# Issuing the reloads of the split weight pieces from DRAM into W: the queue that carries them and the semaphores around them

A Trainium2 kernel in raw Bass, reviewed for correctness before it was run.

## The reference

~~~python
import numpy as np
import jax
import jax.numpy as jnp
def _softmax(x, axis=-1):
    return jax.nn.softmax(x, axis=axis)
def _gelu(x):
    return jax.nn.gelu(x, approximate=True)
def _silu(x):
    return jax.nn.silu(x)
def _sigmoid(x):
    return jax.nn.sigmoid(x)
def _layernorm(x, axis=-1, eps=1e-05):
    m = jnp.mean(x, axis=axis, keepdims=True)
    v = jnp.var(x, axis=axis, keepdims=True)
    return (x - m) / jnp.sqrt(v + eps)
def _scatter_add(tgt, idx, src, axis=0):
    return tgt.at[idx].add(src)
def _segment_sum(src, seg, n):
    return jax.ops.segment_sum(src, seg, n)
kernel_name = 'mk_flamingo_gated_d1_seqx_r2_4f3292'
def setup_inputs(seed: int=0):
    np.random.seed(seed)
    _w = jnp.asarray
    def _rec_inputs():
        import jax
        import jax.numpy as jnp
        _rk = jax.random.key(seed)
        x = 0.0001212 + 1 * jax.random.normal(jax.random.fold_in(_rk, 1), (4, 1024, 1024), jnp.float32)
        _lenS = 1024 - jax.random.randint(jax.random.fold_in(_rk, 7), (4,), 0, max(1, 1024 // 4) + 1, jnp.int32)
        _lenS2 = 1024 - jax.random.randint(jax.random.fold_in(_rk, 8), (4,), 0, max(1, 1024 // 4) + 1, jnp.int32)
        _ctx_2048P = jax.random.normal(jax.random.fold_in(_rk, 11), (4, 16, 1024), jnp.float32)
        _ctx_2048c = jax.random.dirichlet(jax.random.fold_in(_rk, 511), 0.3 * jnp.ones((16,), jnp.float32), (4, 1024))
        _ctx_2048t = jnp.einsum('bsk,bkd->bsd', _ctx_2048c, _ctx_2048P)
        _ctx_2048t = _ctx_2048t * jax.lax.rsqrt(jnp.mean(jnp.square(_ctx_2048t)) + 1e-12) * 0.953939
        ctx_2048 = 0.000173663 + 1.0001 * (_ctx_2048t + 0.3 * jax.random.normal(jax.random.fold_in(_rk, 611), (4, 1024, 1024), jnp.float32))
        _g = jax.random.normal(jax.random.fold_in(_rk, 9001), (2, 1), jnp.float32)
        _g = jnp.sign(_g) * jnp.maximum(jnp.abs(_g), 1.0) + (_g == 0) * 1.0
        g_xattn = _g[0]
        g_ffn = _g[1]
        return (x, ctx_2048, g_xattn, g_ffn)
    x, ctx_2048, g_xattn, g_ffn = _rec_inputs()
    def _L0_xattn_setup():
        import jax, jax.numpy as jnp
        import numpy as np
        B_DIM, T_DIM, C_DIM = (16, 512, 1024)
        def _wkv(w, u, k, v):
            Bn, Tn, Cn = k.shape
            NEG_INF = jnp.float32(-1e+38)
            def step(carry, kv_t):
                p, q, o = carry
                kt, vt = kv_t
                no = jnp.maximum(o, u + kt)
                A = jnp.exp(o - no)
                E = jnp.exp(u + kt - no)
                y = (A * p + E * vt) / (A * q + E)
                no2 = jnp.maximum(w + o, kt)
                A2 = jnp.exp(w + o - no2)
                E2 = jnp.exp(kt - no2)
                return ((A2 * p + E2 * vt, A2 * q + E2, no2), y)
            init = (jnp.zeros((Bn, Cn), k.dtype), jnp.zeros((Bn, Cn), k.dtype), jnp.full((Bn, Cn), NEG_INF, k.dtype))
            kT = jnp.moveaxis(k, 1, 0)
            vT = jnp.moveaxis(v, 1, 0)
            _, yT = jax.lax.scan(step, init, (kT, vT))
            return jnp.moveaxis(yT, 0, 1)
        key = jax.random.key(seed)
        k1, k2, k3, k4 = jax.random.split(key, 4)
        w = -jnp.exp(jax.random.normal(k1, (C_DIM,), jnp.float32))
        u = jax.random.normal(k2, (C_DIM,), jnp.float32)
        k = jax.random.normal(k3, (B_DIM, T_DIM, C_DIM), jnp.float32)
        v = jax.random.normal(k4, (B_DIM, T_DIM, C_DIM), jnp.float32)
        return {'B': B_DIM, 'T': T_DIM, 'C': C_DIM, 'w': w, 'u': u, 'k': k, 'v': v}
    _L0_xattn_all = _L0_xattn_setup()
    _L0_xattn_in = {k: v for k, v in _L0_xattn_all.items() if k in ('w', 'u')}
    del _L0_xattn_all
    def _L0_ffn_setup():
        import jax, jax.numpy as jnp
        import numpy as np
        key = jax.random.key(seed)
        k1, k2, k3, k4, k5 = jax.random.split(key, 5)
        B, L, H, N = (2, 1024, 1024, 4096)
        x = jax.random.normal(k1, (B, L, H), dtype=jnp.float32)
        W0 = jax.random.normal(k2, (N, H), dtype=jnp.float32) * (1.0 / np.sqrt(H))
        bias0 = jax.random.normal(k3, (N,), dtype=jnp.float32) * 0.02
        W1 = jax.random.normal(k4, (H, N), dtype=jnp.float32) * (1.0 / np.sqrt(N))
        bias1 = jax.random.normal(k5, (H,), dtype=jnp.float32) * 0.02
        return {'x': x, 'W0': W0, 'bias0': bias0, 'W1': W1, 'bias1': bias1}
    _L0_ffn_all = _L0_ffn_setup()
    _L0_ffn_in = {k: v for k, v in _L0_ffn_all.items() if k in ('W0', 'bias0', 'W1', 'bias1')}
    del _L0_ffn_all
    return {'x': x, 'ctx_2048': ctx_2048, 'g_xattn': g_xattn, 'g_ffn': g_ffn, 'L0_xattn_w': _L0_xattn_in['w'], 'L0_xattn_u': _L0_xattn_in['u'], 'L0_ffn_W0': _L0_ffn_in['W0'], 'L0_ffn_bias0': _L0_ffn_in['bias0'], 'L0_ffn_W1': _L0_ffn_in['W1'], 'L0_ffn_bias1': _L0_ffn_in['bias1']}
def reference(x, ctx_2048, g_xattn, g_ffn, L0_xattn_w, L0_xattn_u, L0_ffn_W0, L0_ffn_bias0, L0_ffn_W1, L0_ffn_bias1):
    import jax
    import jax.numpy as jnp
    def _L0_xattn_ref(B, T, C, w, u, k, v):
        import jax, jax.numpy as jnp
        import numpy as np
        B_DIM, T_DIM, C_DIM = (16, 512, 1024)
        def _wkv(w, u, k, v):
            Bn, Tn, Cn = k.shape
            NEG_INF = jnp.float32(-1e+38)
            def step(carry, kv_t):
                p, q, o = carry
                kt, vt = kv_t
                no = jnp.maximum(o, u + kt)
                A = jnp.exp(o - no)
                E = jnp.exp(u + kt - no)
                y = (A * p + E * vt) / (A * q + E)
                no2 = jnp.maximum(w + o, kt)
                A2 = jnp.exp(w + o - no2)
                E2 = jnp.exp(kt - no2)
                return ((A2 * p + E2 * vt, A2 * q + E2, no2), y)
            init = (jnp.zeros((Bn, Cn), k.dtype), jnp.zeros((Bn, Cn), k.dtype), jnp.full((Bn, Cn), NEG_INF, k.dtype))
            kT = jnp.moveaxis(k, 1, 0)
            vT = jnp.moveaxis(v, 1, 0)
            _, yT = jax.lax.scan(step, init, (kT, vT))
            return jnp.moveaxis(yT, 0, 1)
        return _wkv(w, u, k, v)
    def _L0_ffn_ref(x, W0, bias0, W1, bias1):
        import jax, jax.numpy as jnp
        import numpy as np
        B, L, H = x.shape
        X = x.reshape(-1, H).astype(jnp.float16)
        D = jnp.dot(X.astype(jnp.float32), W0.T) + bias0
        D = jax.nn.gelu(D, approximate=False).astype(jnp.float16)
        E = jnp.dot(D.astype(jnp.float32), W1.T) + bias1
        return E.astype(jnp.float16).reshape(B, L, H)
    x = x + jnp.tanh(g_xattn[0]) * _L0_xattn_ref(4, 1024, 1024, L0_xattn_w, L0_xattn_u, _layernorm(x, axis=-1), ctx_2048)
    x = x + jnp.tanh(g_ffn[0]) * _L0_ffn_ref(_layernorm(x, axis=-1), L0_ffn_W0, L0_ffn_bias0, L0_ffn_W1, L0_ffn_bias1)
    return x
_drawn_inputs = setup_inputs
def setup_inputs(seed=0):
    import zlib
    import numpy as np
    out = dict(_drawn_inputs(seed))
    spreads = {}
    factors = {'L0_ffn_bias0': 6.154, 'L0_ffn_bias1': 4.195}
    for name, (base, spread) in spreads.items():
        noise = np.random.default_rng([zlib.crc32(name.encode()), seed]).standard_normal(out[name].shape)
        drawn = base * np.exp(spread * noise) if base else spread * noise
        out[name] = jnp.asarray(drawn.astype(out[name].dtype))
    for name, factor in factors.items():
        out[name] = (out[name] * factor).astype(out[name].dtype)
    return out
~~~

## The kernel before

This version passed the check below.

~~~python
from contextlib import ExitStack
import numpy as np
import concourse.bass as bass
from concourse import mybir
ALU = mybir.AluOpType
ACT = mybir.ActivationFunctionType
F32 = mybir.dt.float32
F16 = mybir.dt.float16
P = 128
B, L, H, N = 4, 1024, 1024, 4096
CB = H // P
TILES = L // P
HALF = 512
HT = HALF // P
UNITS = 2 * CB
NB = N // P
Q = 4
STEPS = NB // Q
GROUPS1 = 2 * NB
GROUPS = GROUPS1 + 2 * CB
SLOTS = 4 * NB
BANKS = 3
RING1, RING2 = 5, 3
EPS = 1e-5
W_SCALE = 1024.0
U_MAX = 88.0
SEED = 1e-30
UNIT_SLOT = {}
LN1_SLOT = {}
LN2_SLOT = {}
def place_front():
    for i, k in enumerate((5, 6, 9, 12, 14, 17, 20, 22)):
        UNIT_SLOT[CB + i] = k
    for i, k in enumerate((37, 38, 41, 44, 46, 49, 52, 54, 64, 65, 68, 71, 73, 76, 79, 81)):
        UNIT_SLOT[UNITS + i] = k
    for i in range(HT):
        LN1_SLOT[HT + i] = 1 + i
        LN1_SLOT[2 * HT + i] = 33 + i
        LN1_SLOT[3 * HT + i] = 60 + i
        LN2_SLOT[HT + i] = (27 + i, 29 + i)
    for i in range(TILES):
        LN2_SLOT[TILES + i] = (88 + 2 * i, 90 + 2 * i)
    for i in range(HT):
        LN1_SLOT[2 * TILES + i] = 107 + i
    for b in (1, 2):
        at, n, T = SLOTS * b, UNITS * (b + 1), TILES * (b + 1)
        for i, k in enumerate((1, 4, 8, 12, 16, 20, 24, 28, 37, 40, 44, 48, 52, 56, 60, 64)):
            UNIT_SLOT[n + i] = at + k
        for i in range(HT):
            LN1_SLOT[T + HT + i] = at + 33 + i
            if b + 2 < B:
                LN1_SLOT[T + TILES + i] = at + 119 + i
        for i in range(TILES):
            LN2_SLOT[T + i] = (at + 72 + 6 * i, at + 75 + 6 * i)
place_front()
UNITS_AT = {k: [n for n in UNIT_SLOT if UNIT_SLOT[n] == k] for k in set(UNIT_SLOT.values())}
LN1_AT = {k: T for T, k in LN1_SLOT.items()}
X2T_AT = {k[0]: T for T, k in LN2_SLOT.items()}
X2_AT = {k[1]: T for T, k in LN2_SLOT.items()}
def group_of(b, k):
    if k < GROUPS1:
        return GROUPS * b + k
    return GROUPS * b + GROUPS1 + (k - GROUPS1) // Q if k % Q == Q - 1 else None
def ring_slot(g):
    if g < NB:
        return g % RING1, g // RING1
    slot = (g - NB) % RING2
    return slot, (g - NB) // RING2 + len(range(slot, NB, RING1))
def build(nc, x, xT, vT, g_xattn, g_ffn, w, u, wrow, w0, bias0, w1, bias1, out):
    x2_dram = nc.dram_tensor("x2_dram", (B, CB, P, 2, HALF), F32).ap()
    x2_view = x2_dram.rearrange("b (h c) p u t -> b c u p h t", h=2)
    parts_dram = nc.dram_tensor("parts_dram", (2 * STEPS, P, 2 * Q * 1024), F16).ap()
    with ExitStack() as ctx:
        def sb(name, shape, dt=F32):
            return ctx.enter_context(nc.sbuf_tensor(name, shape, dt))
        def ps(name, shape, dt=F32):
            return ctx.enter_context(nc.psum_tensor(name, shape, dt))
        def sem(name):
            return ctx.enter_context(nc.semaphore(name))
        def sems(name, n=2):
            return [sem(f"{name}{i}") for i in range(n)]
        ident, ident16 = sb("ident", [P, P]), sb("ident16", [P, P], F16)
        gates, tg = sb("gates", [P, 2]), sb("tg", [P, 2])
        power, negt = sb("power", [P, 1]), sb("negt", [P, TILES])
        w_u, wn, decay = sb("w_u", [P, 2, CB]), sb("wn", [P, CB]), sb("decay", [P, CB])
        wp, uu, bonus, shift = sb("wp", [P, CB]), sb("uu", [P, CB]), sb("bonus", [P, CB]), sb("shift", [P, CB])
        grow = sb("grow", [P, H])
        b0, b1 = sb("b0", [P, NB]), sb("b1", [P, CB])
        xin = sb("xin", [P, HT, H])
        stats, mv, rstd = sb("stats", [P, 2, 2, 6]), sb("mv", [P, 2, 2, 2]), sb("rstd", [P, 2, 2, 2])
        xh = sb("xh", [P, H], F16)
        V = sb("V", [P, 2, HALF])
        S = sb("S", [P, 2, 2, HALF + 1])
        state = sb("state", [P, UNITS, 2])
        X2 = sb("X2", [P, UNITS, HALF])
        XT = sb("XT", [P, CB, L], F16)
        DT = sb("DT", [P, NB, L], F16)
        stage = sb("stage", [P, RING2, 1024])
        W = sb("W", [P, 2, 2, Q, 1024], F16)
        e16 = sb("e16", [P, 2, HALF], F16)
        xo = sb("xo", [P, 2, L])
        ring = [stage[:, i, :] for i in range(RING2)] + [xo[:, i, :] for i in range(2)]
        acc = [ps(f"acc{i}", [P, HALF]) for i in range(BANKS)]
        front = [ps(f"front{i}", [P, 2, HALF]) for i in range(2)]
        back = ps("back", [P, CB, P], F16)
        s_const, s_pool0, s_dve0, s_act0 = (sem(f"s_{n}") for n in ("const", "pool0", "dve0", "act0"))
        x_landed, v_landed, xT_landed = sems("x_landed", HT), sems("v_landed"), sems("xT_landed", 4)
        x2_stored, xo_landed, out_stored = sems("x2_stored"), sems("xo_landed"), sems("out_stored")
        wst_landed, w_landed, w_stored = sems("wst_landed", RING1), sems("w_landed"), sems("w_stored")
        bn_done, mv_done, ve_done, rstd_done = (sems(n) for n in ("bn_done", "mv_done", "ve_done", "rstd_done"))
        xn_done, xn_ready, xh_ready = sem("xn_done"), sem("xn_ready"), sem("xh_ready")
        kt_done, e_ready, y_done, x2_done = (sem(n) for n in ("kt_done", "e_ready", "y_done", "x2_done"))
        seeded, ev_done, q_done, p_done, den_done, num_done, rec_done, begun, saved = (
            sem(n) for n in ("seeded", "ev_done", "q_done", "p_done", "den_done", "num_done", "rec_done", "begun",
                             "saved"))
        x2t_done, xt_done, xt_copied = sem("x2t_done"), sem("xt_done"), sem("xt_copied")
        hi_done, ws_done, lo_done = sem("hi_done"), sem("ws_done"), sem("lo_done")
        mm_done, acc_drained, out_added = sem("mm_done"), sem("acc_drained"), sem("out_added")
        block = ctx.enter_context(nc.Block())
        def unit_banks(n):
            if n < CB and n % 3 == 2:
                return acc[0][:, :], acc[1][:, :]
            pair = front[n % 3 if n < CB else n % 2]
            return pair[:, 0, :], pair[:, 1, :]
        def last_stage_of(b):
            return GROUPS * (b + 1)
        @block.sync
        def _(sp):
            def load_x(T):
                half, slot = T // HT, T % HT
                if half:
                    sp.wait_ge(kt_done, CB * half)
                sp.dma_start(xin[:, slot, :], x[T]).then_inc(x_landed[slot], 16)
            def load_v(n):
                if n >= 2:
                    sp.wait_ge(ev_done, n - 1)
                sp.dma_start(V[:, n % 2, :], vT[n // UNITS, n % UNITS]).then_inc(v_landed[n % 2], 16)
            def load_xT(n):
                b, i = divmod(n, UNITS)
                if n >= 4:
                    sp.wait_ge(x2_done, n - 3)
                if b:
                    sp.wait_ge(x2t_done, TILES * (b - 1) + HT * (i // CB + 1))
                    sp.wait_ge(x2_stored[(b - 1) % 2], 16 * CB * ((b - 1) // 2 + 1))
                sp.dma_start(X2[:, i, :], xT[b, i]).then_inc(xT_landed[n % 4], 16)
            def store_x2(n):
                b, i = divmod(n, UNITS)
                sp.wait_ge(x2_done, n + 1)
                sp.dma_start(x2_dram[b, i // 2], X2[:, i - 1:i + 1, :]).then_inc(x2_stored[b % 2], 16)
            def load_piece(g):
                slot, n = ring_slot(g)
                if n:
                    sp.wait_ge(lo_done, NB if g < NB + RING2 and g >= NB else g - (RING1 if g < NB else RING2) + 1)
                src = w0[g] if g < NB else w1[g - NB]
                sp.dma_start(ring[slot], src).then_inc(wst_landed[slot], 16)
            def store_piece(g):
                s = g // Q
                sp.wait_ge(lo_done, g + 1)
                sp.dma_start(parts_dram[s].rearrange("p (a q n) -> p a q n", a=2, q=Q)[:, :, g % Q, :],
                             W[:, s % 2, :, g % Q, :]).then_inc(w_stored[s % 2], 16)
            def load_parts(s, groups):
                sp.wait_ge(mm_done, groups)
                sp.dma_start(W[:, s % 2, :, :, :].rearrange("p a q n -> p (a q n)"), parts_dram[s])\
                    .then_inc(w_landed[s % 2], 16)
            def load_xo(b, s):
                if b or s >= 2:
                    sp.wait_ge(out_stored[s % 2], 16 * (HT * b + s // 2))
                sp.wait_ge(x2_stored[b % 2], 16 * CB * (b // 2 + 1))
                if b == 0 and s < 2:
                    sp.wait_ge(lo_done, NB)
                sp.dma_start(xo[:, s % 2, :].rearrange("p (h t) -> p h t", h=2), x2_view[b, s // 2, s % 2])\
                    .then_inc(xo_landed[s % 2], 16)
            def store_out(b, s):
                sp.wait_ge(out_added, 2 * CB * b + 2 * (s + 1))
                sp.dma_start(out[b, s], xo[:, s % 2, :]).then_inc(out_stored[s % 2], 16)
            for T in range(HT):
                load_x(T)
            load_v(0)
            load_v(1)
            for n in range(4):
                load_xT(n)
            for g in range(RING1):
                load_piece(g)
            for n in range(CB):
                load_v(n + 2)
                if n < 4:
                    for g in (2 * n, 2 * n + 1):
                        store_piece(g)
                        load_piece(g + RING1)
                load_xT(n + 4)
                if n % 2:
                    store_x2(n)
                if n == 5:
                    for T in range(HT, 2 * HT):
                        load_x(T)
            for b in range(B):
                for k in range(SLOTS):
                    K = SLOTS * b + k
                    if b == 0:
                        if 1 <= k <= NB - 2 * Q:
                            store_piece(k - 1 + 2 * Q)
                            if k - 1 + 2 * Q + RING1 < NB:
                                load_piece(k - 1 + 2 * Q + RING1)
                        if k == NB - Q:
                            sp.wait_ge(w_stored[0], 16 * NB // 2)
                            load_parts(0, NB - Q)
                            sp.wait_ge(w_stored[1], 16 * NB // 2)
                        if NB <= k < 2 * NB - Q and k % Q == 0:
                            load_parts((k - NB) // Q + 1, k)
                        if k == NB + 2 * Q:
                            for g in range(NB, NB + RING2):
                                load_piece(g)
                        g = None
                        if GROUPS1 - Q < k <= GROUPS1:
                            g = NB + k - GROUPS1 + Q - 1
                        elif GROUPS1 < k <= SLOTS - 2 * Q and (k - GROUPS1 - 1) % (2 * Q) < Q:
                            g = NB + Q * ((k - GROUPS1 - 1) // (2 * Q) + 1) + (k - GROUPS1 - 1) % (2 * Q)
                        if g is not None:
                            if g + RING2 < 2 * NB:
                                load_piece(g + RING2)
                            store_piece(g)
                        if k == SLOTS - 2 * Q:
                            sp.wait_ge(w_stored[0], 16 * NB)
                            sp.wait_ge(w_stored[1], 16 * NB)
                            load_parts(0, group_of(0, k - 1) + 1)
                    elif k % (2 * Q) == 0 and not (b == B - 1 and k == SLOTS - 2 * Q):
                        load_parts((k // (2 * Q) + 1) % (2 * STEPS),
                                   GROUPS * b if k == 0 else group_of(b, k - 1) + 1)
                    for n in UNITS_AT.get(K, ()):
                        if n + 2 < UNITS * B:
                            load_v(n + 2)
                        if n % UNITS < UNITS - 4:
                            load_xT(n + 4)
                        if n % 2 == 0 and n % UNITS:
                            store_x2(n - 1)
                        if n % CB == CB - 1 and (n + 1) // CB < 2 * B:
                            for T in range((n + 1) // CB * HT, ((n + 1) // CB + 1) * HT):
                                load_x(T)
                    for n in UNITS_AT.get(K - 4, ()):
                        if n % UNITS == UNITS - 1:
                            store_x2(n)
                    for n in UNITS_AT.get(K + 3, ()):
                        if n % UNITS == 0:
                            for i in range(4):
                                load_xT(n + i)
                    if k >= GROUPS1 - 2 and (k + 2) % (2 * Q) == 0 and k + 2 < SLOTS:
                        load_xo(b, (k + 2 - GROUPS1) // (2 * Q))
                    if k >= GROUPS1 + 2 * Q and k % (2 * Q) == 2:
                        store_out(b, (k - GROUPS1) // (2 * Q) - 1)
                    if b and k == 2:
                        store_out(b - 1, STEPS - 1)
            store_out(B - 1, STEPS - 1)
            for slot in range(2):
                sp.wait_ge(out_stored[slot], 16 * HT * B)
        @block.gpsimd
        def _(pool):
            nc.gpsimd.memset(ident[:, :], 0.0).then_inc(s_pool0, 1)
            nc.gpsimd.memset(power[:, :], -0.5).then_inc(s_pool0, 1)
            nc.gpsimd.iota(negt[:, :], [[-P, TILES]], base=0, channel_multiplier=-1,
                           allow_small_or_imprecise_dtypes=True).then_inc(s_pool0, 1)
            nc.gpsimd.memset(state[:, 0:CB, :], SEED).then_inc(s_pool0, 1)
            pool.wait_ge(s_pool0, 4)
            nc.gpsimd.affine_select(out=ident[:, :], in_=ident[:, :], compare_op=ALU.not_equal, fill=1.0,
                                    base=0, pattern=[[-1, P]], channel_multiplier=1).then_inc(s_pool0, 1)
            pool.wait_ge(s_pool0, 5)
            nc.gpsimd.tensor_copy(ident16[:, :], ident[:, :]).then_inc(s_pool0, 1)
            def rstd_of(i, T):
                pool.wait_ge(ve_done[i], T + 1)
                nc.gpsimd.tensor_tensor(rstd[:, i, T % 2, 1:2], rstd[:, i, T % 2, 0:1], power[:, :], ALU.pow)\
                    .then_inc(rstd_done[i], 1)
            def residual(n):
                pool.wait_ge(y_done, n + 1)
                pool.wait_ge(xT_landed[n % 4], 16 * (n // 4 + 1))
                slot = X2[:, n % UNITS, :]
                nc.gpsimd.tensor_tensor(slot, slot, S[:, n % 2, 1, 0:HALF], ALU.add).then_inc(x2_done, 1)
            def lo_piece(g):
                pool.wait_ge(ws_done, g + 1)
                nc.gpsimd.tensor_tensor(W[:, (g // Q) % 2, 1, g % Q, :], ring[ring_slot(g)[0]],
                                        W[:, (g // Q) % 2, 0, g % Q, :], ALU.subtract).then_inc(lo_done, 1)
            for T in range(HT):
                rstd_of(0, T)
            for n in range(CB):
                if n < 4:
                    lo_piece(2 * n)
                residual(n)
                if n < 4:
                    lo_piece(2 * n + 1)
            for T in range(HT):
                rstd_of(1, T)
            for b in range(B):
                for k in range(SLOTS):
                    K = SLOTS * b + k
                    if K + 1 in LN1_AT:
                        rstd_of(0, LN1_AT[K + 1])
                    if K in X2T_AT:
                        rstd_of(1, X2T_AT[K])
                    for n in UNITS_AT.get(K - 3, ()):
                        residual(n)
                    if b == 0 and 1 <= k <= NB - 2 * Q:
                        lo_piece(k - 1 + 2 * Q)
                    if b == 0 and GROUPS1 - Q <= k < GROUPS1:
                        lo_piece(NB + k - GROUPS1 + Q)
                    if b == 0 and GROUPS1 <= k < SLOTS - 2 * Q and k % (2 * Q) < Q:
                        lo_piece(NB + Q * ((k - GROUPS1) // (2 * Q) + 1) + k % Q)
        @block.scalar
        def _(act):
            for to, src in ((grow[:, :], wrow), (w_u[:, 0, :], w), (w_u[:, 1, :], u), (gates[:, 0:1], g_xattn),
                            (gates[:, 1:2], g_ffn), (b0[:, :], bias0), (b1[:, :], bias1)):
                act.dma_start(to, src).then_inc(s_const, 16)
            act.wait_ge(s_const, 16 * 7)
            act.wait_ge(s_dve0, 3)
            nc.scalar.activation(tg[:, :], gates[:, :], ACT.Tanh).then_inc(s_act0, 1)
            nc.scalar.activation(decay[:, :], wn[:, :], ACT.Exp).then_inc(s_act0, 1)
            act.wait_ge(s_dve0, 5)
            nc.scalar.activation(bonus[:, :], uu[:, :], ACT.Exp).then_inc(s_act0, 1)
            def exps(n):
                act.wait_ge(kt_done, n + 1)
                if n == 0:
                    act.wait_ge(s_dve0, 6)
                bank = unit_banks(n)[0]
                nc.scalar.activation(bank, bank, ACT.Exp, bias=shift[:, n % CB:n % CB + 1]).then_inc(e_ready, 1)
            def copy_xt(T):
                act.wait_ge(xt_done, T + 1)
                tile = T % TILES
                nc.scalar.activation(XT[:, :, P * tile:P * (tile + 1)], back[:, :, :], ACT.Copy)\
                    .then_inc(xt_copied, 1)
            def hi_piece(g):
                s = g // Q
                slot, n = ring_slot(g)
                act.wait_ge(wst_landed[slot], 16 * (n + 1))
                if 2 <= s < STEPS:
                    act.wait_ge(mm_done, g - 2 * Q + 1)
                elif s >= STEPS:
                    v = s - STEPS
                    act.wait_ge(mm_done, GROUPS1 - Q * (2 - v) + Q if v < 2 else GROUPS1 + 2 * (v - 1))
                if g % Q == 0 and s >= 2:
                    act.wait_ge(w_stored[s % 2], 16 * Q * (s // 2))
                nc.scalar.activation(W[:, s % 2, 0, g % Q, :], ring[slot], ACT.Copy, scale=W_SCALE)\
                    .then_inc(hi_done, 1)
                act.wait_ge(hi_done, g + 1)
                nc.scalar.activation(ring[slot], ring[slot], ACT.Copy, scale=W_SCALE).then_inc(ws_done, 1)
            def gelu(b, k):
                m = GROUPS * b + k
                half, nb = divmod(k, NB) if b == 0 else (k % 2, k // 2)
                act.wait_ge(mm_done, m + 1)
                nc.scalar.activation(DT[:, nb, HALF * half:HALF * (half + 1)], acc[m % BANKS][:, :], ACT.Gelu,
                                     bias=b0[:, nb:nb + 1], scale=1.0 / W_SCALE).then_inc(acc_drained, 1)
            def round_e(b, g):
                m = GROUPS * b + GROUPS1 + g
                act.wait_ge(mm_done, m + 1)
                if b or g >= 2:
                    act.wait_ge(out_added, 2 * CB * b + g - 1)
                nc.scalar.activation(e16[:, g % 2, :], acc[m % BANKS][:, :], ACT.Identity,
                                     bias=b1[:, g // 2:g // 2 + 1], scale=1.0 / W_SCALE).then_inc(acc_drained, 1)
            for n in range(CB):
                exps(n)
                if n < 4:
                    hi_piece(2 * n)
                    hi_piece(2 * n + 1)
            for T in range(HT):
                copy_xt(T)
            for b in range(B):
                for k in range(SLOTS):
                    K = SLOTS * b + k
                    for n in UNITS_AT.get(K, ()):
                        exps(n)
                    if K in X2_AT:
                        copy_xt(X2_AT[K])
                    if k < GROUPS1:
                        gelu(b, k)
                    elif k % Q == Q - 1:
                        round_e(b, (k - GROUPS1) // Q)
                    if b == 0 and k < NB - 2 * Q:
                        hi_piece(k + 2 * Q)
                    if b == 0 and GROUPS1 - Q - 1 <= k < GROUPS1 - 1:
                        hi_piece(NB + k - GROUPS1 + Q + 1)
                    if b == 0 and GROUPS1 - 1 <= k < SLOTS - 2 * Q - 1 and (k + 1) % (2 * Q) < Q:
                        hi_piece(NB + Q * ((k + 1 - GROUPS1) // (2 * Q) + 1) + (k + 1) % Q)
        @block.vector
        def _(dve):
            def stats_of(i, T, halves, free):
                if T >= 2:
                    dve.wait_ge(free, T - 1)
                if T >= 1:
                    dve.wait_ge(mv_done[i], T)
                for h in range(2):
                    nc.vector.bn_stats(stats[:, i, h, :], halves[h]).then_inc(bn_done[i], 1)
                dve.wait_ge(bn_done[i], 2 * T + 2)
                nc.vector.bn_aggr(mv[:, i, T % 2, :], stats[:, i, :, :].rearrange("p h k -> p (h k)"))\
                    .then_inc(mv_done[i], 1)
                dve.wait_ge(mv_done[i], T + 1)
                nc.vector.tensor_scalar(rstd[:, i, T % 2, 0:1], mv[:, i, T % 2, 1:2], EPS, None, ALU.add)\
                    .then_inc(ve_done[i], 1)
            def stats_x(T):
                dve.wait_ge(x_landed[T % HT], 16 * (T // HT + 1))
                stats_of(0, T, [xin[:, T % HT, 0:HALF], xin[:, T % HT, HALF:H]], xn_done)
            def norm_x(T):
                row = xin[:, T % HT, :]
                dve.wait_ge(rstd_done[0], T + 1)
                nc.vector.tensor_scalar(row, row, mv[:, 0, T % 2, 0:1], rstd[:, 0, T % 2, 1:2],
                                        ALU.subtract, ALU.mult).then_inc(xn_done, 1)
                dve.wait_ge(xn_done, T + 1)
                if T == 0:
                    dve.wait_ge(s_dve0, 2)
                    dve.wait_ge(s_pool0, 6)
                nc.vector.scalar_tensor_tensor(row, grow[:, :], negt[:, T % TILES:T % TILES + 1], row,
                                               ALU.mult, ALU.add).then_inc(xn_ready, 1)
            def post(T):
                dve.wait_ge(x2t_done, T + 1)
                rows = front[T % 2]
                stats_of(1, T, [rows[:, 0, :], rows[:, 1, :]], xh_ready)
                dve.wait_ge(rstd_done[1], T + 1)
                if T:
                    dve.wait_ge(xt_done, T)
                nc.vector.tensor_scalar(xh[:, :], rows[:, :, :].rearrange("p h c -> p (h c)"),
                                        mv[:, 1, T % 2, 0:1], rstd[:, 1, T % 2, 1:2],
                                        ALU.subtract, ALU.mult).then_inc(xh_ready, 1)
            def unit(n):
                b, i, j, c = n // UNITS, n % UNITS, n % 2, n % CB
                E, EV = unit_banks(n)
                S_p, S_q = S[:, j, 0, :], S[:, j, 1, :]
                if n >= 2:
                    dve.wait_ge(x2_done, n - 1)
                dve.wait_ge(v_landed[j], 16 * (n // 2 + 1))
                if i < CB:
                    nc.vector.tensor_scalar(state[:, i, 0:1], V[:, j, 0:1], SEED, None, ALU.mult)\
                        .then_inc(begun, 1)
                    dve.wait_ge(begun, CB * b + i + 1)
                else:
                    dve.wait_ge(saved, CB * b + c + 1)
                nc.vector.tensor_copy(S[:, j, :, 0], state[:, i, :]).then_inc(seeded, 1)
                dve.wait_ge(e_ready, n + 1)
                nc.vector.tensor_tensor(EV, E, V[:, j, :], ALU.mult).then_inc(ev_done, 1)
                dve.wait_ge(seeded, n + 1)
                nc.vector.tensor_tensor_scan(S_q[:, 1:], decay[:, c:c + 1].to_broadcast([P, HALF]), E,
                                             S_q[:, 0:1], ALU.mult, ALU.add).then_inc(q_done, 1)
                dve.wait_ge(ev_done, n + 1)
                nc.vector.tensor_tensor_scan(S_p[:, 1:], decay[:, c:c + 1].to_broadcast([P, HALF]), EV,
                                             S_p[:, 0:1], ALU.mult, ALU.add).then_inc(p_done, 1)
                dve.wait_ge(q_done, n + 1)
                nc.vector.scalar_tensor_tensor(E, E, bonus[:, c:c + 1], S_q[:, 0:HALF], ALU.mult, ALU.add)\
                    .then_inc(den_done, 1)
                dve.wait_ge(p_done, n + 1)
                nc.vector.scalar_tensor_tensor(EV, EV, bonus[:, c:c + 1], S_p[:, 0:HALF], ALU.mult, ALU.add)\
                    .then_inc(num_done, 1)
                if i < CB:
                    nc.vector.tensor_copy(state[:, i + CB, :], S[:, j, :, HALF]).then_inc(saved, 1)
                dve.wait_ge(den_done, n + 1)
                nc.vector.reciprocal(S_q[:, 0:HALF], E).then_inc(rec_done, 1)
                dve.wait_ge(num_done, n + 1)
                dve.wait_ge(rec_done, n + 1)
                nc.vector.scalar_tensor_tensor(S_q[:, 0:HALF], EV, tg[:, 0:1], S_q[:, 0:HALF],
                                               ALU.mult, ALU.mult).then_inc(y_done, 1)
            def add_out(b, g):
                s, half = divmod(g, 2)
                dve.wait_ge(acc_drained, GROUPS * b + GROUPS1 + g + 1)
                dve.wait_ge(xo_landed[s % 2], 16 * (HT * b + s // 2 + 1))
                o = xo[:, s % 2, HALF * half:HALF * (half + 1)]
                nc.vector.scalar_tensor_tensor(o, e16[:, half, :], tg[:, 1:2], o, ALU.mult, ALU.add)\
                    .then_inc(out_added, 1)
            dve.wait_ge(s_const, 16 * 7)
            nc.vector.tensor_scalar(wp[:, :], w_u[:, 0, :], 0.0, None, ALU.max).then_inc(s_dve0, 1)
            nc.vector.tensor_scalar(grow[:, :], grow[:, :], 0.0, None, ALU.max).then_inc(s_dve0, 1)
            nc.vector.tensor_scalar(wn[:, :], w_u[:, 0, :], 0.0, None, ALU.min).then_inc(s_dve0, 1)
            dve.wait_ge(s_dve0, 3)
            nc.vector.tensor_tensor(uu[:, :], w_u[:, 1, :], wp[:, :], ALU.add).then_inc(s_dve0, 1)
            dve.wait_ge(s_dve0, 4)
            nc.vector.tensor_scalar(uu[:, :], uu[:, :], U_MAX, None, ALU.min).then_inc(s_dve0, 1)
            dve.wait_ge(s_dve0, 5)
            nc.vector.tensor_scalar(shift[:, :], uu[:, :], 0.0, -0.5, ALU.max, ALU.mult).then_inc(s_dve0, 1)
            dve.wait_ge(s_pool0, 6)
            stats_x(0)
            for T in range(HT):
                if T + 1 < HT:
                    stats_x(T + 1)
                norm_x(T)
            dve.wait_ge(s_act0, 3)
            for n in range(CB):
                unit(n)
            for T in range(HT):
                post(T)
            for b in range(B):
                for k in range(SLOTS):
                    K = SLOTS * b + k
                    if K + 1 in LN1_AT:
                        stats_x(LN1_AT[K + 1])
                    if K in LN1_AT:
                        norm_x(LN1_AT[K])
                    for n in UNITS_AT.get(K, ()):
                        unit(n)
                    if K in X2T_AT:
                        post(X2T_AT[K])
                    if k > GROUPS1 and k % Q == 1 and k >= GROUPS1 + Q:
                        add_out(b, (k - GROUPS1) // Q - 1)
                    if b and k == 1:
                        add_out(b - 1, 2 * CB - 1)
            add_out(B - 1, 2 * CB - 1)
        @block.tensor
        def _(pe):
            def transpose_piece(n, j):
                c = n % CB
                bank = unit_banks(n)[0]
                return nc.tensor.transpose(bank[:, P * j:P * (j + 1)], xin[:, j, P * c:P * (c + 1)], ident[:, :])
            def unit(n):
                b, i = divmod(n, UNITS)
                if i % CB == 0:
                    pe.wait_ge(xn_ready, TILES * b + HT * (i // CB) + HT)
                    if n:
                        pe.wait_ge(xh_ready, TILES * b if b else HT)
                pe.wait_ge(y_done, n - 1 if n >= CB else n - 2)
                for j in range(HT):
                    mm = transpose_piece(n, j)
                mm.then_inc(kt_done, 1)
            def tokens_x2(T):
                b, tile = divmod(T, TILES)
                h = tile // HT
                pe.wait_ge(x2_done, UNITS * b + CB * (h + 1))
                pe.wait_ge(y_done, UNITS * b + (UNITS if b else CB * (h + 1)))
                if T >= 2:
                    pe.wait_ge(xh_ready, T - 1)
                for c in range(CB):
                    mm = nc.tensor.transpose(front[T % 2][:, c // HT, P * (c % HT):P * (c % HT + 1)],
                                             X2[:, CB * h + c, P * (tile % HT):P * (tile % HT + 1)], ident[:, :])
                mm.then_inc(x2t_done, 1)
            def channels_x2(T):
                pe.wait_ge(xh_ready, T + 1)
                if T:
                    pe.wait_ge(xt_copied, T)
                for c in range(CB):
                    mm = nc.tensor.transpose(back[:, c, :], xh[:, P * c:P * (c + 1)], ident16[:, :])
                mm.then_inc(xt_done, 1)
            def group1(b, k):
                m = GROUPS * b + k
                if b == 0:
                    half, nb = divmod(k, NB)
                    if half == 0:
                        pe.wait_ge(lo_done, nb + 1)
                    elif nb % Q == 0:
                        pe.wait_ge(w_landed[(nb // Q) % 2], 16 * (nb // Q // 2 + 1))
                else:
                    nb, half = divmod(k, 2)
                    if k % (2 * Q) == 0:
                        pe.wait_ge(w_landed[(nb // Q) % 2], 16 * (Q + CB * (b - 1) + nb // Q // 2 + 1))
                if m >= BANKS:
                    pe.wait_ge(acc_drained, m - BANKS + 1)
                for c in range(CB):
                    for part in range(2):
                        mm = nc.tensor.matmul(acc[m % BANKS][:, :], W[:, (nb // Q) % 2, part, nb % Q, P * c:P * (c + 1)],
                                              XT[:, c, HALF * half:HALF * (half + 1)],
                                              start=(c == 0 and part == 0), stop=(c == CB - 1 and part == 1))
                mm.then_inc(mm_done, 1)
            def quarter2(b, k):
                g, q = divmod(k - GROUPS1, Q)
                s, half = divmod(g, 2)
                m = GROUPS * b + GROUPS1 + g
                if b == 0 and half == 0:
                    pe.wait_ge(lo_done, NB + Q * s + q + 1)
                if b and half == 0 and q == 0:
                    pe.wait_ge(w_landed[s % 2], 16 * (Q + CB * (b - 1) + Q + s // 2 + 1))
                if q == 0:
                    pe.wait_ge(acc_drained, m - BANKS + 1)
                if g == 0 and q == Q - 1:
                    pe.wait_ge(acc_drained, GROUPS * b + GROUPS1)
                for c in range(CB):
                    nb = CB * q + c
                    for part in range(2):
                        mm = nc.tensor.matmul(acc[m % BANKS][:, :], W[:, s % 2, part, q, P * c:P * (c + 1)],
                                              DT[:, nb, HALF * half:HALF * (half + 1)],
                                              start=(nb == 0 and part == 0), stop=(nb == NB - 1 and part == 1))
                if q == Q - 1:
                    mm.then_inc(mm_done, 1)
            pe.wait_ge(s_pool0, 6)
            for j in range(HT):
                pe.wait_ge(xn_ready, j + 1)
                for n in range(3):
                    mm = transpose_piece(n, j)
                    if j == HT - 1:
                        mm.then_inc(kt_done, 1)
            for n in range(3, CB):
                unit(n)
            for T in range(HT):
                tokens_x2(T)
                if T:
                    channels_x2(T - 1)
            channels_x2(HT - 1)
            for b in range(B):
                for k in range(SLOTS):
                    K = SLOTS * b + k
                    for n in UNITS_AT.get(K, ()):
                        unit(n)
                    if K in X2_AT:
                        channels_x2(X2_AT[K])
                    if K in X2T_AT:
                        tokens_x2(X2T_AT[K])
                    if k == 0:
                        pe.wait_ge(xt_copied, TILES * (b + 1) if b else HT)
                    if b == 0 and k == NB:
                        pe.wait_ge(xt_copied, TILES)
                    if k < GROUPS1:
                        group1(b, k)
                    else:
                        quarter2(b, k)
def kernel(x, ctx_2048, g_xattn, g_ffn, L0_xattn_w, L0_xattn_u, L0_ffn_W0, L0_ffn_bias0, L0_ffn_W1,
           L0_ffn_bias1):
    import concourse.bacc as bacc
    from concourse.bass_utils import run_bass_kernel_spmd
    def blocks(v, n):
        return np.asarray(v).reshape(n, P).T
    def units(v):
        return np.asarray(v).reshape(B, 2, HALF, CB, P).transpose(0, 1, 3, 4, 2).reshape(B, UNITS, P, HALF)
    arrays = {
        "x": np.asarray(x).reshape(B * TILES, P, H),
        "xT": units(x),
        "vT": units(ctx_2048),
        "g_xattn": np.broadcast_to(np.asarray(g_xattn).reshape(1, 1), (P, 1)),
        "g_ffn": np.broadcast_to(np.asarray(g_ffn).reshape(1, 1), (P, 1)),
        "w": blocks(L0_xattn_w, CB),
        "u": blocks(L0_xattn_u, CB),
        "wrow": np.broadcast_to(np.asarray(L0_xattn_w).reshape(1, H), (P, H)),
        "w0": np.asarray(L0_ffn_W0).reshape(NB, P, CB, P).transpose(0, 3, 2, 1).reshape(NB, P, 1024),
        "bias0": blocks(L0_ffn_bias0, NB),
        "w1": np.asarray(L0_ffn_W1).reshape(CB, P, Q, CB, P).transpose(0, 2, 4, 3, 1).reshape(NB, P, 1024),
        "bias1": blocks(L0_ffn_bias1, CB),
    }
    arrays = {n: np.ascontiguousarray(a) for n, a in arrays.items()}
    nc = bacc.Bacc("TRN2", target_bir_lowering=False, num_devices=1)
    args = {n: nc.dram_tensor(f"{n}_in", a.shape, mybir.dt.from_np(a.dtype), kind="ExternalInput").ap()
            for n, a in arrays.items()}
    out = nc.dram_tensor("out", (B, CB, P, L), F32, kind="ExternalOutput").ap()
    build(nc, **args, out=out)
    r = run_bass_kernel_spmd(nc, [{f"{n}_in": a for n, a in arrays.items()}], core_ids=[0])
    return r.results[0]["out"].reshape(B, H, L).transpose(0, 2, 1)
~~~

## The change

The split fp16 weight parts kept in `parts_dram` are reloaded into the two-slot buffer `W` for the second half of batch 0 and for every later batch. The change moves most of these reloads from the sync queue to the scalar engine's queue, through a shared helper `parts_to_w`. The scalar engine has already waited for the same `mm_done` values in `gelu` and `round_e`, so each reload can be issued as soon as the matmuls free its slot, without queueing behind the sync engine's other waits. The two reloads that follow the stores directly, both of step 0, stay on sync.

~~~diff
--- before.py
+++ after.py
@@ -123,8 +123,11 @@
             pair = front[n % 3 if n < CB else n % 2]
             return pair[:, 0, :], pair[:, 1, :]
         def last_stage_of(b):
             return GROUPS * (b + 1)
+        def parts_to_w(engine, s):
+            engine.dma_start(W[:, s % 2, :, :, :].rearrange("p a q n -> p (a q n)"), parts_dram[s])\
+                .then_inc(w_landed[s % 2], 16)
         @block.sync
         def _(sp):
             def load_x(T):
                 half, slot = T // HT, T % HT
@@ -159,10 +162,9 @@
                 sp.dma_start(parts_dram[s].rearrange("p (a q n) -> p a q n", a=2, q=Q)[:, :, g % Q, :],
                              W[:, s % 2, :, g % Q, :]).then_inc(w_stored[s % 2], 16)
             def load_parts(s, groups):
                 sp.wait_ge(mm_done, groups)
-                sp.dma_start(W[:, s % 2, :, :, :].rearrange("p a q n -> p (a q n)"), parts_dram[s])\
-                    .then_inc(w_landed[s % 2], 16)
+                parts_to_w(sp, s)
             def load_xo(b, s):
                 if b or s >= 2:
                     sp.wait_ge(out_stored[s % 2], 16 * (HT * b + s // 2))
                 sp.wait_ge(x2_stored[b % 2], 16 * CB * (b // 2 + 1))
@@ -204,10 +206,8 @@
                         if k == NB - Q:
                             sp.wait_ge(w_stored[0], 16 * NB // 2)
                             load_parts(0, NB - Q)
                             sp.wait_ge(w_stored[1], 16 * NB // 2)
-                        if NB <= k < 2 * NB - Q and k % Q == 0:
-                            load_parts((k - NB) // Q + 1, k)
                         if k == NB + 2 * Q:
                             for g in range(NB, NB + RING2):
                                 load_piece(g)
                         g = None
@@ -222,11 +222,8 @@
                         if k == SLOTS - 2 * Q:
                             sp.wait_ge(w_stored[0], 16 * NB)
                             sp.wait_ge(w_stored[1], 16 * NB)
                             load_parts(0, group_of(0, k - 1) + 1)
-                    elif k % (2 * Q) == 0 and not (b == B - 1 and k == SLOTS - 2 * Q):
-                        load_parts((k // (2 * Q) + 1) % (2 * STEPS),
-                                   GROUPS * b if k == 0 else group_of(b, k - 1) + 1)
                     for n in UNITS_AT.get(K, ()):
                         if n + 2 < UNITS * B:
                             load_v(n + 2)
                         if n % UNITS < UNITS - 4:
@@ -323,8 +320,11 @@
                 act.wait_ge(xt_done, T + 1)
                 tile = T % TILES
                 nc.scalar.activation(XT[:, :, P * tile:P * (tile + 1)], back[:, :, :], ACT.Copy)\
                     .then_inc(xt_copied, 1)
+            def load_parts(s, groups):
+                act.wait_ge(mm_done, groups)
+                parts_to_w(act, s)
             def hi_piece(g):
                 s = g // Q
                 slot, n = ring_slot(g)
                 act.wait_ge(wst_landed[slot], 16 * (n + 1))
@@ -361,8 +361,13 @@
                 copy_xt(T)
             for b in range(B):
                 for k in range(SLOTS):
                     K = SLOTS * b + k
+                    if b == 0 and NB <= k < 2 * NB - Q and k % Q == 0:
+                        load_parts((k - NB) // Q + 1, k)
+                    if b and k % (2 * Q) == 0 and not (b == B - 1 and k == SLOTS - 2 * Q):
+                        load_parts((k // (2 * Q) + 1) % (2 * STEPS),
+                                   GROUPS * b if k == 0 else group_of(b, k - 1) + 1)
                     for n in UNITS_AT.get(K, ()):
                         exps(n)
                     if K in X2_AT:
                         copy_xt(X2_AT[K])
~~~

## The check

The check is the build for the chip, then a run in the instruction-level simulator with its race detector on. The run must end, and the outputs must be finite and agree with the reference within bounds. The ways it can end:

A. it passes
B. a data race: two accesses to the same memory (SBUF, PSUM or DRAM) that nothing orders, a PSUM bank conflict among them
C. a semaphore race: a wait that different increments can meet, or an increment or clear that is not ordered with a wait and can change what the wait sees
D. deadlock or hang: instructions wait on each other for ever, whether the build finds the cycle, the simulator stops, or the run times out
E. NaN or inf turns up in an output or on the way
F. wrong values: finite, but they differ from the reference by more than the check allows
G. a read of memory that was never written or still holds another tile's data, or an access out of bounds
H. the build refuses the kernel: no space, an operand or instruction that the hardware rules do not allow, or a check of the builder such as low-precision accumulation
I. the chip stops the program with an error

## The review, before the run

**Deadlock.** At the top of slot k the scalar engine waits `mm_done >= k`. `gelu(b, k-1)` already waited for exactly that value. At k = 0 of a later batch, `round_e(b-1, 15)` already waited for `80*b`. The new waits therefore block nothing further. Each reload is issued four slots (batch 0) or eight slots (later batches) before the tensor engine needs it, and no scalar wait in front of it depends on that later group. Safe.

**Counts of `w_landed`.** In batch 0 the even slot gets s = 0 (sync) and 2, 4, 6 (scalar), and the odd slot gets 1, 3, 5, 7, so four each. Sync's step 0 at k = 120 is the fifth even load, and `16 * (Q + CB*(b-1) + nb//Q//2 + 1)` asks for 80. Later batches issue s = 1..15, 0 as before.

**Two queues incrementing one semaphore.** Load 2 needs `mm_done >= 36`. That needs group 32, which waited for load 0 on `w_landed[0]`. In batch 1, load 2 needs `mm_done >= 88`, which follows sync's step 0 load. No wait can be met by the wrong load.

**W against the tensor engine and gpsimd.** The slot's earlier matmuls are covered by `mm_done`. The `hi_piece` and `lo_piece` accesses come before those matmuls through `lo_done`. Safe.

**W against the stores that read it.** `store_piece(g)` is a sync DMA that reads `W[:, s % 2, :, g % Q, :]`, and `w_stored` reports its completion. Step 7 (pieces 28..31, odd slot) is stored at sync slots k = 21..24. Its completion means `w_stored[1] >= 16*16 = 256`.

Before the change, sync executed `sp.wait_ge(w_stored[1], 16 * NB // 2)` at k = 28 and then issued step 1's load into the same odd slot. That wait is still on sync, but `load_parts(1, 32)` is now issued by the scalar engine at k = 32, behind only `act.wait_ge(mm_done, groups)`.

What the scalar engine knows by then:
- Its last wait on `w_stored[1]` is in `hi_piece(28)`: `16 * Q * (s // 2)` = 16*4*3 = 192, which covers steps 1, 3 and 5 only. The next is in `hi_piece(36)`, long after k = 32.
- `mm_done >= 32` proves groups 0..31 finished. Groups 28..31 wait on `lo_done`, the same event that releases the stores, so matmul and store are siblings.
- Sync's `load_parts(0)` reaches the tensor engine through `w_landed[0]` at group 32, which shows only in `mm_done` 33. It is also issued before the `w_stored[1]` wait.
- `copy_xt` and the units up to slot 32 depend on x, V and xT loads that sync issued before k = 28.

So the DMA that overwrites `W[:, 1]` and the four DMAs that read it have no path between them. The DMA page of the Trainium skill gives the completion semaphore as the ordering a kernel author has between DMAs, and these are on different queues. In time the stores have probably finished, but no wait proves it.

The same hole opens at batch 1, k = 0. `load_parts(1, 80)` overwrites the odd slot while pieces 60..63 were stored from it at k = 113..116. The `w_stored[1] >= 512` wait is on sync at k = 120, and the scalar engine knows only 448.

**DRAM side.** Steps 1, 3 and 5 are covered by the 192. Step 6 is covered through `load_parts(0)`, `w_landed[0]` and `mm_done`. Step 7 at k = 56 is covered through later V loads and the unit chain.

**Sync running ahead.** Its remaining loads and stores carry their own waits on `lo_done`, `x2_done`, `x2t_done`, `ev_done`, `kt_done`, `out_added`, `out_stored` and `x2_stored`, and the two reloads left on sync wait for `w_stored` and `mm_done`. None relied on the removed `mm_done` waits.

**Build and numerics.** Shapes, bytes and access patterns are unchanged, and the scalar engine already issues DMAs at start.

Least trusted place: the scalar engine's `load_parts((k - NB) // Q + 1, k)` at k = 32, against sync's `store_piece(28..31)`.

A 0.11, B 0.80, C 0.03, D 0.02, E 0.005, F 0.015, G 0.01, H 0.005, I 0.005

Forecast: B

## The result

The version failed with a data race.

~~~text
RaceCondition: Single-core race (core 0)
WRITE(W) without proper synchronization with prior op READ(W) that updates w_stored1 to 208, but this WRITE only waited on w_stored1 >= 192. Both are SDMA packets (numbered per (queue, engine) ring, over the whole run, in the order their producers registered them): prior is packets on HWDGE queue of SP (qSPDynamicHW) engines 0,1,2,3,4,5,6,7,8,9,10,11,12,13,14,15 (#109 on engine 0); current is packets on HWDGE queue of Activation (qActDynamicHW) engines 0,1,2,3,4,5,6,7,8,9,10,11,12,13,14,15 (#7 on engine 0): different DMA queues, and nothing but a waited semaphore orders packets across queues.  [cut]
Prior Instruction I-256 :  SP DMACopy wait:S[lo_done]>=29 out=[dt.float16@parts_dram_set+7340032:[[4096, 256], [1, 1], [1, 1024]]] in=[dt.float16@W_set+8192:[[16384, 128], [4096, 2], [1, 1024]]] queue=qSPDynamicHW mode=Copy oob_is_err=True cce_op=AluOpType.bypass single_packet=False ant_dge_precooked=False  update:S[w_stored1]+=16
Current Instruction I-1690 : ACT DMACopy wait:S[mm_done]>=32 out=[dt.float16@W_set+8192:[[16384, 128], [1, 8192]]] in=[dt.float16@parts_dram_set+1048576:[[8192, 128], [1, 8192]]] queue=qActDynamicHW mode=Copy oob_is_err=True cce_op=AluOpType.bypass single_packet=False ant_dge_precooked=True  update:S[w_landed1]+=16
~~~

## The repair

A later version passed the same check. Against the failing version:

~~~diff
--- before.py
+++ after.py
@@ -228,7 +228,7 @@
                             load_v(n + 2)
                         if n % UNITS < UNITS - 4:
                             load_xT(n + 4)
-                        if n % 2 == 0 and n % UNITS:
+                        if n % 2 == 0 and n % UNITS and n > CB:
                             store_x2(n - 1)
                         if n % CB == CB - 1 and (n + 1) // CB < 2 * B:
                             for T in range((n + 1) // CB * HT, ((n + 1) // CB + 1) * HT):
@@ -362,6 +362,9 @@
             for b in range(B):
                 for k in range(SLOTS):
                     K = SLOTS * b + k
+                    if (b, k) in ((0, NB), (1, 0)):
+                        for slot in range(2):
+                            act.wait_ge(w_stored[slot], 16 * NB // 2 if b == 0 else 16 * NB)
                     if b == 0 and NB <= k < 2 * NB - Q and k % Q == 0:
                         load_parts((k - NB) // Q + 1, k)
                     if b and k % (2 * Q) == 0 and not (b == B - 1 and k == SLOTS - 2 * Q):
~~~

## Which parts matter

Each of these was run through the same check:

- only the part of the repair at lines 231 to 231 (from `if n % 2 == 0 and n % UNITS:`) of the failing version: failed with a data race, as before
- only the part of the repair at lines 365 to 365 (from `if b == 0 and NB <= k < 2 * NB - Q and k % Q == 0:`) of the failing version: passed the check

## Why

**The fault.** The change moved the reload into `W` from the sync queue to the scalar queue, but left behind the wait that guarded it. Before the change, sync executed `sp.wait_ge(w_stored[1], 16 * NB // 2)` at k = 28 of batch 0. That is a wait for 256, and sync issued step 1's reload into the odd slot only after it. The new helper on the scalar engine has only `act.wait_ge(mm_done, groups)`.

**The arithmetic of the message.**
- The prior instruction waits `lo_done` >= 29, so it is `store_piece(28)`.
- Its DRAM offset 7340032 is 7 × 1048576, which is step 7. Its `W` offset 8192 is the odd slot.
- Steps 1, 3 and 5 put twelve stores of 16 on `w_stored[1]`, giving 192. The first store of step 7 raises it to 208.
- The current instruction waits `mm_done` >= 32 and reads offset 1048576, so it is `load_parts(1, 32)` at k = 32 of batch 0. It overwrites the same odd slot.
- The scalar engine last waited on that semaphore in `hi_piece(28)`, for `16 * Q * (s // 2)` = 192.

`mm_done` >= 32 does not supply the missing order. The matmuls of step 7 and the stores of step 7 both follow from `lo_done`, and neither waits for the other. Sync's own wait for 256 comes after it issues `load_parts(0, NB - Q)`. The matmul group that consumes that load shows only in `mm_done` 33, past the 32 that the reload waits for.

**The repair.** The block on `(b, k) in ((0, NB), (1, 0))` makes the scalar engine wait for `w_stored` before its first reload in batch 0 and again in batch 1. Run alone, this part passed, so it removes the fault. It is a cure. At batch 0 the odd slot has exactly 16 stores before step 9, so 256 can be reached only when all of them have fully landed.

The batch 1 wait closes the same gap by the code. Pieces 60..63 are stored from the odd slot at k = 113..116, the scalar engine knows only 448 from `hi_piece(60)`, and `load_parts(1, 80)` reuses the slot.

The two waits on `w_stored[0]` look redundant by the code. The even slot's next scalar reload waits for a matmul that consumed sync's step 0 load, and sync issued that load after its own `w_stored[0]` wait.

**The unrelated line.** `n > CB` on the `store_x2` condition, run alone, failed with a data race as before. The waits alone passed without it, so it plays no part here. It removes a duplicate: the prologue calls `store_x2(7)` (units 6 and 7) at n = 7, and the loop at n = 8 calls `store_x2(7)` again. That gave `x2_stored[0]` nine increments in batch 0, where the waits count eight.

**Not settled.** The four added waits were not run separately. The batch 1 race is read from the code; the message printed shows only the batch 0 pair. No run shows whether the extra `x2_stored` increment can do harm.

## On a chip

It could do harm on a chip. The DMA page of the Trainium skill gives the completion semaphore as the ordering a kernel author has between DMAs, and the reload waits for none that covers step 7's stores, so a late store could copy step 1's weights into `parts_dram[7]`, and every later reload of step 7 would then give wrong values with no error. In slot order the stores stand eight or more slots ahead of the reload, so it would probably be rare; no chip run is shown.

## The review in hindsight

The forecast was right, and it named the exact pair: the stores of pieces 28..31 on sync against `load_parts(1, 32)` on the scalar engine.

The deciding step was the list under "What the scalar engine knows by then". It found 192 last waited for in `hi_piece(28)`, short of the 256 worked out just above it, and then ruled out `mm_done` by calling matmul and store "siblings". The message shows the same shortfall: an update to 208 against a wait for 192.

One line, not contradicted by any run, left a count undone, which did not affect the result. Under "Sync running ahead" the review accepted that the remaining DMAs "carry their own waits on", among others, `x2_stored`, without counting that semaphore. A count would have found the second `store_x2(7)` at n = 8, which both versions carry and the repair removes.

## What to carry to other kernels

When a DMA moves to another engine's queue, list every wait the old engine had executed before issuing it, including waits many lines earlier for another purpose. Any of them may have been part of the DMA's protection, and moving the DMA takes none of them along. For each buffer the moved DMA overwrites, compare the highest value the new engine has waited for on the readers' completion semaphore with the value the last reader produces. A wait on compute does not by itself cover a DMA that reads the same buffer, because both may be released by one event and finish independently.
